# Window block of depthwise convolutions, feed-forward layers and focused linear attention

A Trainium2 kernel in raw Bass, and a series of changes to it. Each change is traced through the code, then its result is given.

Eight groups of four images pass through a depthwise convolution and feed-forward stage (m = 0 to 7), windowed focused linear attention, and a second such stage (m = 8 to 15). Each engine runs its own instruction stream: Tensor does all matmuls and transposes into eight PSUM banks, Scalar and Vector evacuate and transform them, GpSimd masks values by window, and Sync moves data to and from DRAM. Per-stage semaphores count upwards, so a wait for m + 1 or g + 1 names one item's completion, and they also guard the reuse of SBUF slots and PSUM banks. The attention result `x3` is written to DRAM by `bounce` and read back by `spread` in the row-shifted layout that the second convolution needs. Many Vector instructions that depend on one another are ordered by `link`, which marks and awaits `dve_step`; others await a stage semaphore.

## The inputs

The reference program's inputs, by name, type and shape:

~~~text
x: float32 [32, 64, 16, 16]
L0_conv_dw0_w: float32 [64, 1, 3, 3]
L0_conv_dw0_s: float32 [64]
L0_conv_dw0_b: float32 [64]
L0_conv_f0_w1: float32 [128, 64, 1, 1]
L0_conv_f0_s1: float32 [128]
L0_conv_f0_b1: float32 [128]
L0_conv_f0_w2: float32 [64, 128, 1, 1]
L0_conv_f0_s2: float32 [64]
L0_conv_f0_b2: float32 [64]
L0_conv_wq: float32 [64, 64]
L0_conv_wkv: float32 [128, 64]
L0_conv_pos: float32 [1, 49, 64]
L0_conv_scale_p: float32 [1, 1, 64]
L0_conv_dwc_w: float32 [16, 1, 5, 5]
L0_conv_dwc_b: float32 [16]
L0_conv_proj_w: float32 [64, 64]
L0_conv_proj_b: float32 [64]
L0_conv_dw1_w: float32 [64, 1, 3, 3]
L0_conv_dw1_s: float32 [64]
L0_conv_dw1_b: float32 [64]
L0_conv_f1_w1: float32 [128, 64, 1, 1]
L0_conv_f1_s1: float32 [128]
L0_conv_f1_b1: float32 [128]
L0_conv_f1_w2: float32 [64, 128, 1, 1]
L0_conv_f1_s2: float32 [64]
L0_conv_f1_b2: float32 [64]
~~~

## The kernel

This version passes the check below.

~~~python
from contextlib import ExitStack
import numpy as np
import concourse.bass as bass
from concourse import mybir
F32 = mybir.dt.float32
ALU = mybir.AluOpType
ACT = mybir.ActivationFunctionType
AX_X = mybir.AxisListType.X
B, C, HW, HID = 32, 64, 16, 128
NH, HD, WR = 4, 16, 7
PX = HW * HW
NG = 8
GP = 2
GC = GP * PX
TOK = WR * HW
NT = 5
NS = 2 * NT
TC = 2 * C
GAP = PX + HW
RING = 3
TILES = 4
EPS = 1e-6
CONSTS = [("ident", 128), ("mask_band", 128), ("mask_bot", 128), ("head_mask", NH),
          ("win_band", 3), ("win_bot", 6), ("pad_sum", 128)]
FIRST = [("eye3", 32), ("dw0w", 6), ("dw0s", 2), ("dw0b", 1), ("dw1w", 6), ("dw1s", 2), ("dw1b", 1),
         ("f0b1", 1), ("f0b2", 1), ("f1b1", 1), ("f1b2", 1), ("dwcb", 1), ("projb", 1), ("scale", C), ("pos", C)]
WEIGHTS = [("w1_0", 128), ("f0s1", 128), ("w2_0", C), ("f0s2", C), ("wqk", 128), ("wv", C),
           ("postok", 2 * C), ("proj", 128), ("w1_1", 128), ("f1s1", 128), ("w2_1", C), ("f1s2", C)]
def columns(table):
    at, out = 0, {}
    for name, n in table:
        out[name] = (at, at + n)
        at += n
    return out, at
CCOL, CTOT = columns(CONSTS)
FCOL, FTOT = columns(FIRST)
WCOL, WTOT = columns(WEIGHTS)
def shape_constants():
    c = np.zeros((128, CTOT), np.float32)
    def put(name):
        a, b = CCOL[name]
        return c[:, a:b]
    put("ident")[:] = np.eye(128)
    tok = np.arange(128)
    band_ok = tok < TOK
    wx = np.minimum(tok % HW // WR, 2)
    n_band = tok // HW * WR + tok % HW - WR * wx
    pair, low = tok // 64, tok % 64
    bot_ok = low >= 32
    n_bot = (low // HW - 2) * WR + tok % HW - WR * wx
    same = wx[:, None] == wx[None]
    put("mask_band")[:] = same & band_ok[:, None] & band_ok[None]
    put("mask_bot")[:] = same & bot_ok[:, None] & bot_ok[None] & (pair[:, None] == pair[None])
    put("head_mask")[:] = (tok[:, None] % C // HD) == np.arange(NH)[None]
    put("win_band")[:] = (wx[:, None] == np.arange(3)[None]) & band_ok[:, None]
    for j in range(2):
        put("win_bot")[:, 3 * j:3 * j + 3] = (wx[:, None] == np.arange(3)[None]) & (bot_ok & (pair == j))[:, None]
    n = np.arange(WR * WR)
    right, below = n % WR >= 2, n // WR >= 2
    for row, padding in ((TOK, right), (0, below), (1, right | below)):
        put("pad_sum")[0:WR * WR, row] = padding
    put("mask_band")[TOK] = band_ok & (wx == 2)
    put("mask_bot")[0] = bot_ok & (wx < 2)
    put("mask_bot")[1] = bot_ok & (wx == 2)
    return c, [np.where(ok, n_of, 0) for n_of, ok in ((n_band, band_ok), (n_bot, bot_ok))]
def window_matrix(w):
    t = np.zeros((TOK, HD, TOK), w.dtype)
    for y_out in range(WR):
        for x_out in range(HW):
            for dy in range(5):
                for dx in range(5):
                    y_in, x_in = y_out + dy - 2, x_out + dx - 2
                    if 0 <= y_in < WR and 0 <= x_in < HW and min(x_in // WR, 2) == min(x_out // WR, 2):
                        t[y_in * HW + x_in, :, y_out * HW + x_out] = w[:, 0, dy, dx]
    return t
class Count:
    def __init__(self, sem):
        self.sem, self.n = sem, 0
    def mark(self, ins):
        ins.then_inc(self.sem, 1)
        self.n += 1
        return self.n
def window_block_kernel(nc, x, first, weights, consts, matrix, x3_out, out):
    x_v = x.rearrange("(g i) (e c) h w -> g c (i e) (h w)", i=2 * GP, e=2)
    out_v = out.rearrange("(g j a) c h w -> g (a c) j (h w)", j=GP, a=2)
    with ExitStack() as ctx:
        def sb(name, *shape, dt=F32):
            return ctx.enter_context(nc.sbuf_tensor(name, list(shape), dt))
        def sem(name):
            return ctx.enter_context(nc.semaphore(name))
        ps = ctx.enter_context(nc.psum_tensor("ps", [128, 8 * 512], F32))
        def bank(k, n=1):
            return ps[:, 512 * k:512 * (k + n)]
        P_DW, P_H, P_QK, P_V = 0, 1, 3, 6
        cst = sb("cst", 128, CTOT)
        wts = sb("wts", 128, WTOT)
        fst = sb("fst", 128, FTOT)
        def cc(name, p=128):
            a, b = CCOL[name]
            return cst[0:p, a:b]
        def ww(name, p=128):
            a, b = WCOL[name]
            return wts[0:p, a:b]
        def ff(name, p=128):
            a, b = FCOL[name]
            return fst[0:p, a:b]
        ident = cc("ident")
        xr = sb("xr", 96, RING, 2 * TILES, GAP)
        x3 = sb("x3", 128, 2, GP, GAP)
        x1 = sb("x1", 128, 2, GC)
        hid = sb("hid", 128, 2, 2, GC)
        x2 = sb("x2", 128, NG, GC)
        dwr = sb("dwr", 96, 2, 2, 3)
        dwst = sb("dwst", 96, 2, 2, 3, 32)
        w1t = sb("w1t", 128, 2, 128)
        w2t = sb("w2t", 128, 2, C)
        wqk = sb("wqk_bd", 128, 4, C)
        projc = sb("projc", 128, 1)
        sp = sb("sp", 128, 8, C)
        inv = sb("inv", 128, C)
        etile = sb("etile", 128, C)
        pose = sb("pose", 128, NS, C)
        kpad = sb("kpad", 49, 6, C)
        kpn = sb("kpn", 49, 4)
        tqk = sb("tqk", 128, 2, NS, TC)
        kraw = sb("kraw", 128, NS, C)
        sq = sb("sq", 128, NS, TC)
        t3 = sb("t3", 128, 2, NS, TC)
        s6 = sb("s6", 128, NS, TC)
        nrm = sb("nrm", 128, 4, 20)
        foc = sb("foc", 128, 2, 20)
        kf = sb("kf", 128, NS, C)
        vband = sb("vband", 128, NG, 8, C)
        vbot = sb("vbot", 128, NG, 2, C)
        vmb = sb("vmb", 128, 3, 8, C)
        vmt = sb("vmt", 128, 6, 2, C)
        kv = sb("kv", 128, 18, C)
        den = sb("den", 128, 5, 40)
        q2 = sb("q2", 128, NS, C)
        qt = sb("qt", 128, GP, PX)
        y = sb("y", 128, NG, GC)
        tband = sb("tband", TOK, HD, TOK)
        tbot = sb("tbot", 128, HD, 32)
        fmband = sb("fmband", TOK, NG * 8, C)
        fmbot = sb("fmbot", 128, NG * 2, C)
        f_in, w1_in, w2_in, c_in, t_in = sem("f_in"), sem("w1_in"), sem("w2_in"), sem("c_in"), sem("t_in")
        xr_in = [sem(f"xr_in{k}") for k in range(RING)]
        zeroed, xr_zero = sem("zeroed"), sem("xr_zero")
        x3_ready, dw_ps, x1_ready = sem("x3_ready"), sem("dw_ps"), sem("x1_ready")
        h_ps, h_ready, f_ps, res_ready = sem("h_ps"), sem("h_ready"), sem("f_ps"), sem("res_ready")
        qk_ps, v_ps, tq_ready, kraw_ready, tk_ready = sem("qk_ps"), sem("v_ps"), sem("tq_ready"), sem("kraw_ready"), sem("tk_ready")
        sq_ready, t3_ready, s6_ready = sem("sq_ready"), sem("t3_ready"), sem("s6_ready")
        ratio_ready, foc_ready, kf_ready = sem("ratio_ready"), sem("foc_ready"), sem("kf_ready")
        v_ready, vm_ready = sem("v_ready"), sem("vm_ready")
        kv_ps, kv_ready, ks_ps, prod_ready, q2_ready = sem("kv_ps"), sem("kv_ready"), sem("ks_ps"), sem("prod_ready"), sem("q2_ready")
        qt_ps, qt_ready, y_ps, y_ready = sem("qt_ps"), sem("qt_ready"), sem("y_ps"), sem("y_ready")
        fm_ps, fm_ready = sem("fm_ps"), sem("fm_ready")
        tp_ps, ysum_ready, pj_ps = sem("tp_ps"), sem("ysum_ready"), sem("pj_ps")
        stored = sem("stored")
        exp_ready, ln_ready, pad_root, warmed = sem("exp_ready"), sem("ln_ready"), sem("pad_root"), sem("warmed")
        pads_ps, projc_read = sem("pads_ps"), sem("projc_read")
        abs_ready, u_ready, taps_ready, ffn_ready = sem("abs_ready"), sem("u_ready"), sem("taps_ready"), sem("ffn_ready")
        qk_ready, pad_ratio, pads_focused = sem("qk_ready"), sem("pad_ratio"), sem("pads_focused")
        x3_stored = sem("x3_stored")
        dve_step, pads_taken = sem("dve_step"), sem("pads_taken")
        FM_SLOTS = {4: [0, 1, 2, 3, 4], 8: [5, 6, 7, 8, 9]}
        FM_BANK = [1, 2, 1, 2, 1, 1, 2, 1, 2, 1]
        FM_PARTS = [2, 0, 1, 3, 4, 0, 2, 3, 1, 4]
        LAST = NG + 1
        AHEAD = 2
        FM_FIRST = 5
        DW_BANK = [0, 7] + [0] * 10 + [5, 6, 7, 0]
        def chunk(c):
            return c // 5, FM_PARTS[c]
        def chunks_before(n):
            return sum(len(chunks) for slot, chunks in FM_SLOTS.items() if slot < n)
        def dw_bank(m):
            return bank(DW_BANK[m])
        def turn_bank(g):
            return bank(1 if g < NG - 1 else 3)
        def project_bank(g):
            return bank(2 if g < NG - 1 else 4)
        def loads(m):
            return 48 * len(range(m % RING, m + 1, RING))
        block = ctx.enter_context(nc.Block())
        def taps_of(m, tile, dx):
            v = xr[:, m % RING, :, 0:PX]
            v = v.rearrange("p (j t) n -> p t j n", j=GP) if m < NG else v.rearrange("p (t j) n -> p t j n", j=GP)
            v = v[:, tile].rearrange("p j (h w) -> p j h w", w=HW)
            return v[:, :, :, max(dx, 0):HW + min(dx, 0)]
        @block.sync
        def _(eng):
            eng.dma_start(fst[:, :], first).then_inc(f_in, 16)
            def load(m):
                if m >= RING:
                    eng.wait_ge(dw_ps, m - RING + 1)
                at = xr[:, m % RING, :, :]
                eng.dma_start(at[32:64, :, 0:PX], x_v[m]).then_inc(xr_in[m % RING], 16)
                eng.dma_start(at[0:32, :, HW:PX], x_v[m][:, :, 0:PX - HW]).then_inc(xr_in[m % RING], 16)
                eng.dma_start(at[64:96, :, 0:PX - HW], x_v[m][:, :, HW:PX]).then_inc(xr_in[m % RING], 16)
            def bounce(g):
                eng.wait_ge(x3_ready, g + 1)
                eng.dma_start(x3_out[g], x3[:, g % 2, :, :].rearrange("p j n -> p (j n)")).then_inc(x3_stored, 16)
            def spread(g):
                m = NG + g
                eng.wait_ge(x3_stored, 16 * (g + 1))
                eng.wait_ge(dw_ps, m - RING + 1)
                at = xr[:, m % RING, :, :].rearrange("p (t j) n -> p t (j n)", j=GP)
                n = GP * GAP
                src = x3_out[g].rearrange("(t c) n -> c t n", c=32)
                eng.dma_start(at[32:64], src).then_inc(xr_in[m % RING], 16)
                eng.dma_start(at[0:32, :, HW:n], src[:, :, 0:n - HW]).then_inc(xr_in[m % RING], 16)
                eng.dma_start(at[64:96, :, 0:n - HW], src[:, :, HW:n]).then_inc(xr_in[m % RING], 16)
            def store(g):
                eng.wait_ge(res_ready, NG + g + 1)
                eng.dma_start(out_v[g], y[:, g, :].rearrange("p (j n) -> p j n", j=GP)).then_inc(stored, 16)
            half = WCOL["f0s2"][1]
            load(0)
            eng.dma_start(wts[:, 0:half], weights[:, 0:half]).then_inc(w1_in, 16)
            load(1)
            eng.dma_start(wts[:, half:WTOT], weights[:, half:WTOT]).then_inc(w2_in, 16)
            for m in range(2, NG):
                load(m)
            for g in range(NG):
                bounce(g)
                spread(g)
                if 1 <= g < 4:
                    store(g - 1)
            for g in range(3, NG):
                store(g)
            eng.wait_ge(stored, 16 * NG)
        @block.gpsimd
        def _(eng):
            eng.memset(x3[:, :, :, PX:GAP], 0.0).then_inc(zeroed, 1)
            eng.memset(wqk[:, :, :], 0.0).then_inc(zeroed, 1)
            eng.wait_ge(c_in, 16)
            def mask_band(g):
                eng.wait_ge(v_ready, 2 * (g + 1))
                if g >= 1:
                    eng.wait_ge(kv_ps, g)
                for w in range(3):
                    last = eng.tensor_scalar(vmb[:, w, :, :], vband[:, g, :, :], cc("win_band")[:, w:w + 1], 0.0,
                                             ALU.mult, ALU.add)
                last.then_inc(vm_ready, 1)
            def mask_bot(g):
                eng.wait_ge(v_ready, 2 * (g + 1))
                if g >= 1:
                    eng.wait_ge(kv_ps, g)
                for w in range(6):
                    last = eng.tensor_scalar(vmt[:, w, :, :], vbot[:, g, :, :], cc("win_bot")[:, w:w + 1], 0.0,
                                             ALU.mult, ALU.add)
                last.then_inc(vm_ready, 1)
            for g in range(NG):
                mask_bot(g)
                mask_band(g)
        @block.scalar
        def _(eng):
            def widened(m):
                s = m // NG
                eng.wait_ge(dw_ps, m + 1)
                if m >= 2:
                    eng.wait_ge(res_ready, m - 1)
                eng.activation(x1[:, m % 2, :], dw_bank(m), ACT.Identity, bias=ff(f"dw{s}b")).then_inc(x1_ready, 1)
            def hidden(m):
                s = m // NG
                for a in range(2):
                    eng.wait_ge(h_ps, 2 * m + a + 1)
                    if m >= 2 and a == 0:
                        eng.wait_ge(f_ps, m - 1)
                    eng.activation(hid[:, m % 2, a, :], bank(P_H + a), ACT.Relu,
                                   bias=ff(f"f{s}b1")).then_inc(h_ready, 1)
            def take_v(g):
                eng.wait_ge(v_ps, g + 1)
                src = ps[:, 512 * P_V:512 * P_V + 1024].rearrange("p (a n) -> p a n", a=2)
                eng.activation(vband[:, g, :, :].rearrange("p (t a) c -> p a t c", a=2),
                               src[:, :, 0:4 * C].rearrange("p a (t c) -> p a t c", c=C), ACT.Copy).then_inc(v_ready, 1)
                eng.activation(vbot[:, g, :, :], src[:, :, 4 * C:5 * C], ACT.Copy).then_inc(v_ready, 1)
            def squares(g):
                eng.wait_ge(tq_ready, g + 1)
                eng.wait_ge(tk_ready, g + 1)
                if g >= 1:
                    eng.wait_ge(ratio_ready, g)
                eng.activation(sq[:, :, :], tqk[:, g % 2, :, :], ACT.Square).then_inc(sq_ready, 1)
            def sixth(g):
                eng.wait_ge(t3_ready, g + 1)
                if g >= 1:
                    eng.wait_ge(ratio_ready, g)
                eng.activation(s6[:, :, :], t3[:, g % 2, :, :], ACT.Square).then_inc(s6_ready, 1)
            def ratio(g):
                eng.wait_ge(ratio_ready, g + 1)
                eng.activation(foc[:, g % 2, :], nrm[:, 3, :], ACT.Sqrt).then_inc(foc_ready, 1)
            def take_qt(g):
                eng.wait_ge(qt_ps, g + 1)
                eng.activation(qt[:, :, :], bank(P_V).rearrange("p (j n) -> p j n", j=GP), ACT.Copy).then_inc(qt_ready, 1)
            def take_kv(g):
                eng.wait_ge(kv_ps, g + 1)
                if g >= 1:
                    eng.wait_ge(y_ps, g)
                src = ps[:, 512 * P_QK:512 * P_QK + 1536].rearrange("p (k n) -> p k n", k=3)[:, :, 0:384]
                for h in range(NH):
                    last = eng.activation(kv[:, :, :].rearrange("p (k s) c -> p k (s c)", k=3)[:, :, h:384:NH],
                                          src[:, :, h:384:NH], ACT.Copy, scale=cc("head_mask")[:, h:h + 1])
                last.then_inc(kv_ready, 1)
            def take_y(g):
                eng.wait_ge(y_ps, g + 1)
                eng.activation(y[:, g, :], bank(P_V + 1), ACT.Copy).then_inc(y_ready, 1)
            def take_fm(c):
                eng.wait_ge(fm_ps, c + 1)
                half, part = chunk(c)
                if part < 4:
                    src = bank(FM_BANK[c])[0:TOK].rearrange("p (d s h) -> p s d h", d=4, h=NH)
                    dst = fmband[:, 32 * half:32 * half + 32, 16 * part:16 * part + 16]
                else:
                    src = bank(FM_BANK[c]).rearrange("p (d s h) -> p s d h", d=HD, h=NH)
                    dst = fmbot[:, 8 * half:8 * half + 8, :]
                eng.activation(dst.rearrange("p s (d h) -> p s d h", h=NH), src, ACT.Copy).then_inc(fm_ready, 1)
            eng.wait_ge(f_in, 16)
            eng.wait_ge(abs_ready, 1)
            eng.activation(sp[:, 1, :], sp[:, 0, :], ACT.Exp, scale=-1.0).then_inc(exp_ready, 1)
            eng.wait_ge(u_ready, 1)
            eng.activation(sp[:, 3, :], sp[:, 2, :], ACT.Ln).then_inc(ln_ready, 1)
            eng.wait_ge(w1_in, 16)
            eng.dma_start(cst[:, :], consts).then_inc(c_in, 16)
            widened(0)
            hidden(0)
            eng.wait_ge(pad_ratio, 1)
            eng.activation(kpn[:, 2:3], kpn[:, 3:4], ACT.Sqrt).then_inc(pad_root, 1)
            widened(1)
            hidden(1)
            squares(0)
            widened(2)
            sixth(0)
            hidden(2)
            take_v(0)
            ratio(0)
            widened(3)
            hidden(3)
            eng.dma_start(tband[:, :, :], matrix).then_inc(t_in, 16)
            eng.dma_start(tbot[32:64, :, :], matrix[0:32, :, 0:32]).then_inc(t_in, 16)
            eng.dma_start(tbot[96:128, :, :], matrix[0:32, :, 0:32]).then_inc(t_in, 16)
            eng.wait_ge(c_in, 16)
            for n in range(2, LAST):
                g1, g2 = n - 1, n - 2
                squares(g1)
                take_kv(g2)
                widened(n + AHEAD)
                sixth(g1)
                take_v(g1)
                hidden(n + AHEAD)
                take_qt(g2)
                ratio(g1)
                for k in FM_SLOTS.get(n, []):
                    take_fm(k)
                take_y(g2)
            widened(LAST + AHEAD)
            take_kv(NG - 1)
            take_qt(NG - 1)
            hidden(LAST + AHEAD)
            take_y(NG - 1)
            for m in range(LAST + AHEAD + 1, 2 * NG):
                widened(m)
                hidden(m)
        @block.tensor
        def _(eng):
            def conv(m):
                s = m // NG
                eng.wait_ge(xr_in[m % RING], loads(m))
                if m == 0:
                    eng.wait_ge(xr_zero, 2)
                elif m == 2:
                    eng.wait_ge(res_ready, 1)
                elif 2 < m < 12:
                    eng.wait_ge(res_ready, m)
                elif m == 12:
                    eng.wait_ge(kv_ready, NG)
                elif m == 13:
                    eng.wait_ge(qt_ready, NG)
                elif m == 14:
                    eng.wait_ge(y_ready, NG)
                elif m == 15:
                    eng.wait_ge(res_ready, 12)
                for dx in (0, -1, 1):
                    for tile in range(TILES):
                        dst = dw_bank(m)[32 * tile:32 * tile + 32].rearrange("p (r w) -> p r w", w=HW)
                        last = eng.matmul(dst[:, :, max(-dx, 0):HW - max(dx, 0)], dwst[:, s, tile % 2, dx + 1, :],
                                          taps_of(m, tile, dx), start=(dx == 0), stop=(dx == 1))
                last.then_inc(dw_ps, 1)
            def ffn1(m):
                s = m // NG
                eng.wait_ge(x1_ready, m + 1)
                if m >= 1:
                    eng.wait_ge(h_ready, 2 * m)
                n = m - AHEAD
                if n > min(FM_SLOTS):
                    eng.wait_ge(fm_ready, chunks_before(n))
                if FM_FIRST <= n < LAST:
                    eng.wait_ge(x3_ready, n - FM_FIRST + 1)
                elif n == LAST:
                    eng.wait_ge(x3_ready, 7)
                for a in range(2):
                    p = slice(64 * a, 64 * a + 64)
                    eng.matmul(bank(P_H + a), w1t[p, s, :], x1[p, m % 2, :], start=True, stop=True).then_inc(h_ps, 1)
            def ffn2(m):
                s = m // NG
                for a in range(2):
                    eng.wait_ge(h_ready, 2 * m + a + 1)
                    last = eng.matmul(dw_bank(m)[64 * a:64 * a + 64], w2t[:, s, :], hid[:, m % 2, a, :], start=True, stop=True)
                last.then_inc(f_ps, 1)
            def project_qk(g):
                if g == 0:
                    eng.wait_ge(qk_ready, 1)
                eng.wait_ge(res_ready, g + 1)
                if g == 1:
                    eng.wait_ge(kraw_ready, 1)
                    eng.wait_ge(tq_ready, 1)
                if g >= 2:
                    eng.wait_ge(kv_ready, g - 1)
                for t in range(4):
                    at = PX * (t % 2) + TOK * (t // 2)
                    for a in range(2):
                        p = slice(64 * a, 64 * a + 64)
                        o = 512 * (P_QK + a) + TC * t
                        eng.matmul(ps[:, o:o + TC], x2[p, g, at:at + 128], wqk[p, 2 * a:2 * a + 2, :],
                                   start=True, stop=True)
                for j in range(GP):
                    at, o = PX * j + PX - 64, 512 * (P_QK + 2)
                    last = eng.matmul(ps[64 * j:64 * j + 64, o:o + 2 * TC], x2[:, g, at:at + 64],
                                      wqk[:, :, :].rearrange("p s c -> p (s c)"), start=True, stop=True)
                last.then_inc(qk_ps, 1)
            def pad_sums():
                eng.wait_ge(c_in, 16)
                eng.wait_ge(v_ready, 2)
                eng.wait_ge(pads_focused, 1)
                eng.matmul(bank(7)[:, 447:448], ww("proj"), ff("dwcb"), start=True, stop=True)
                eng.matmul(bank(7)[:, 448:512], cc("pad_sum", 49), kpad[:, 5, :], start=True, stop=True).then_inc(pads_ps, 1)
            def project_v(g):
                if g == 0:
                    eng.wait_ge(res_ready, 2)
                if g >= 1:
                    eng.wait_ge(prod_ready, g)
                for t in range(4):
                    at = PX * (t % 2) + TOK * (t // 2)
                    for a in range(2):
                        p = slice(64 * a, 64 * a + 64)
                        o = 512 * (P_V + a) + C * t
                        eng.matmul(ps[:, o:o + C], x2[p, g, at:at + 128], ww("wv")[p], start=True, stop=True)
                for j in range(GP):
                    at = PX * j + PX - 64
                    for a in range(2):
                        p = slice(64 * a, 64 * a + 64)
                        o = 512 * (P_V + a) + 4 * C
                        last = eng.matmul(ps[64 * j:64 * j + 64, o:o + C], x2[p, g, at:at + 64], ww("wv")[p],
                                          start=True, stop=True)
                last.then_inc(v_ps, 1)
            def key_value(g):
                eng.wait_ge(kf_ready, g + 1)
                eng.wait_ge(vm_ready, 2 * (g + 1))
                if g + 1 < NG:
                    eng.wait_ge(kraw_ready, g + 2)
                    eng.wait_ge(tq_ready, g + 2)
                for t in range(4):
                    b, j = divmod(t, 2)
                    for a in range(2):
                        o = 512 * (P_QK + j) + 192 * b
                        eng.matmul(ps[64 * a:64 * a + 64, o:o + 192], kf[:, 4 * a + t, :],
                                   vmb[:, :, 2 * t + a, :], start=True, stop=True)
                for a in range(2):
                    o = 512 * (P_QK + 2)
                    last = eng.matmul(ps[64 * a:64 * a + 64, o:o + 384], kf[:, 8 + a, :],
                                      vmt[:, :, a, :], start=True, stop=True)
                last.then_inc(kv_ps, 1)
            def key_sum(g):
                eng.wait_ge(kf_ready, g + 1)
                eng.wait_ge(v_ready, 2 * (g + 1))
                if g == 0:
                    eng.wait_ge(projc_read, 1)
                    eng.wait_ge(pads_taken, 1)
                if g >= 1:
                    eng.wait_ge(qt_ready, g)
                    eng.wait_ge(y_ready, g)
                o = 512 * P_V
                eng.matmul(ps[:, o:o + 512], cc("mask_band"), kf[:, 0:8, :].rearrange("p s c -> p (s c)"), start=True, stop=True)
                eng.matmul(ps[:, o + 512:o + 640], cc("mask_bot"), kf[:, 8:10, :].rearrange("p s c -> p (s c)"),
                           start=True, stop=True).then_inc(ks_ps, 1)
            def turn_q(g):
                eng.wait_ge(q2_ready, g + 1)
                eng.wait_ge(v_ready, 2 * min(g + 2, NG))
                v = bank(P_V).rearrange("p (j n) -> p j n", j=GP)
                eng.transpose(v[:, :, PX - 64:PX], q2[:, 8:10, :].rearrange("p s c -> p (s c)"), ident)
                for t in range(4):
                    b, j = divmod(t, 2)
                    last = eng.transpose(v[:, j, TOK * b:TOK * b + TOK], q2[0:TOK, 2 * t:2 * t + 2, :].rearrange("p s c -> p (s c)"), cc("ident", TOK)[:, 0:TOK])
                last.then_inc(qt_ps, 1)
            def attend(g):
                eng.wait_ge(kv_ready, g + 1)
                eng.wait_ge(qt_ready, g + 1)
                for j in range(GP):
                    for wy in range(3):
                        for wx in range(3):
                            slot = (6 * j + 3 * wy + wx if wy < 2 else 12 + 3 * j + wx)
                            ry, rx = slice(WR * wy, min(WR * wy + WR, HW)), slice(WR * wx, min(WR * wx + WR, HW))
                            for a in range(2):
                                p = slice(64 * a, 64 * a + 64)
                                src = qt[p, j, :].rearrange("p (h w) -> p h w", w=HW)[:, ry, rx]
                                dst = ps[p, 512 * (P_V + 1) + PX * j:512 * (P_V + 1) + PX * j + PX]
                                dst = dst.rearrange("p (h w) -> p h w", w=HW)[:, ry, rx]
                                last = eng.matmul(dst, kv[p, slot, :], src, start=True, stop=True)
                last.then_inc(y_ps, 1)
            def window_conv(c):
                half, part = chunk(c)
                if c == 0:
                    eng.wait_ge(t_in, 48)
                same = [k for k in range(c) if FM_BANK[k] == FM_BANK[c]]
                if same:
                    eng.wait_ge(fm_ready, same[-1] + 1)
                eng.wait_ge(v_ready, 8 * (half + 1))
                gs = slice(4 * half, 4 * half + 4)
                out_ps = bank(FM_BANK[c])
                if part < 4:
                    for d in range(4):
                        dc = 4 * part + d
                        last = eng.matmul(out_ps[0:TOK, 128 * d:128 * d + 128], tband[:, dc, :],
                                          vband[0:TOK, gs, :, NH * dc:NH * dc + NH].rearrange("p g s h -> p (g s) h"),
                                          start=True, stop=True)
                else:
                    for dc in range(HD):
                        for p in (slice(32, 64), slice(96, 128)):
                            last = eng.matmul(out_ps[p, 32 * dc:32 * dc + 32], tbot[p, dc, :],
                                              vbot[p, gs, :, NH * dc:NH * dc + NH].rearrange("p g s h -> p (g s) h"),
                                              start=True, stop=True)
                last.then_inc(fm_ps, 1)
            def turn_fm(g):
                if g < 4:
                    eng.wait_ge(fm_ready, chunks_before(g + FM_FIRST))
                    eng.wait_ge(h_ready, 2 * (g + FM_FIRST + AHEAD))
                elif g == NG - 1:
                    eng.wait_ge(kv_ready, NG)
                else:
                    eng.wait_ge(fm_ready, 10)
                    eng.wait_ge(h_ready, 22)
                if g >= 1:
                    eng.wait_ge(ysum_ready, g)
                v = turn_bank(g).rearrange("p (j n) -> p j n", j=GP)
                eng.transpose(v[:, :, PX - 64:PX], fmbot[:, 2 * g:2 * g + 2, :].rearrange("p s c -> p (s c)"), ident)
                for t in range(4):
                    b, j = divmod(t, 2)
                    s = 8 * g + 2 * t
                    last = eng.transpose(v[:, j, TOK * b:TOK * b + TOK],
                                         fmband[:, s:s + 2, :].rearrange("p s c -> p (s c)"), cc("ident", TOK)[:, 0:TOK])
                last.then_inc(tp_ps, 1)
            def project(g):
                eng.wait_ge(ysum_ready, g + 1)
                if g >= 1:
                    eng.wait_ge(x3_ready, g)
                eng.matmul(project_bank(g), ww("proj"), y[:, g, :],
                           start=True, stop=True).then_inc(pj_ps, 1)
            eng.wait_ge(zeroed, 2)
            zeros = wqk[:, :, :].rearrange("p s c -> p (s c)")
            for k in range(7):
                last = eng.matmul(bank(P_H + 1)[:, 0:256], zeros[:, 0:128], zeros, start=True, stop=True)
            last.then_inc(warmed, 1)
            eng.wait_ge(taps_ready, 1)
            conv(0)
            eng.wait_ge(ffn_ready, 1)
            ffn1(0)
            conv(1)
            ffn2(0)
            ffn1(1)
            eng.wait_ge(w2_in, 16)
            project_qk(0)
            ffn2(1)
            conv(2)
            project_qk(1)
            ffn1(2)
            project_v(0)
            ffn2(2)
            pad_sums()
            conv(3)
            ffn1(3)
            ffn2(3)
            for n in range(2, LAST):
                g1, g2, c = n - 1, n - 2, n - FM_FIRST
                if n > 2:
                    project_qk(g1)
                if 0 <= c:
                    turn_fm(c)
                key_sum(g2)
                key_value(g2)
                conv(n + AHEAD)
                if 0 <= c:
                    project(c)
                project_v(g1)
                ffn1(n + AHEAD)
                turn_q(g2)
                ffn2(n + AHEAD)
                for k in FM_SLOTS.get(n, []):
                    window_conv(k)
                attend(g2)
            turn_fm(4)
            key_sum(7)
            project(4)
            conv(11)
            turn_fm(5)
            key_value(7)
            project(5)
            turn_fm(6)
            turn_q(7)
            project(6)
            ffn1(11)
            attend(7)
            conv(12)
            ffn2(11)
            turn_fm(7)
            ffn1(12)
            project(7)
            for m in range(12, 2 * NG - 1):
                conv(m + 1)
                ffn2(m)
                ffn1(m + 1)
            ffn2(2 * NG - 1)
        @block.vector
        def _(eng):
            step = Count(dve_step)
            def link(ins):
                eng.wait_ge(dve_step, step.mark(ins))
            def spread_taps(s):
                link(eng.tensor_tensor(dwr[:, s, :, :], ff(f"dw{s}w", 96).rearrange("p (e x) -> p e x", e=2),
                                       ff(f"dw{s}s", 96).unsqueeze(2).broadcast_to([96, 2, 3]), ALU.mult))
                link(eng.tensor_scalar(dwr[32:64, s, :, 1], dwr[32:64, s, :, 1], 1.0, None, ALU.add))
                return eng.tensor_tensor(dwst[:, s, :, :, :].rearrange("p e x c -> p (e x) c"),
                                         ff("eye3", 96).unsqueeze(1).broadcast_to([96, 6, 32]),
                                         dwr[:, s, :, :].rearrange("p e x -> p (e x)").unsqueeze(2).broadcast_to([96, 6, 32]),
                                         ALU.mult)
            def residual(m):
                s, g = divmod(m, NG)
                eng.wait_ge(f_ps, m + 1)
                eng.wait_ge(x1_ready, m + 1)
                dst = x2[:, g, :] if s == 0 else y[:, g, :]
                eng.scalar_tensor_tensor(dst, dw_bank(m), ff(f"f{s}b2"), x1[:, m % 2, :], ALU.add, ALU.add)\
                   .then_inc(res_ready, 1)
            def qk_src():
                return ps[:, 512 * P_QK:512 * P_QK + NS * TC].rearrange("p (s n) -> p s n", s=NS)
            def q_t(g):
                eng.wait_ge(qk_ps, g + 1)
                if g >= 2:
                    eng.wait_ge(t3_ready, g - 1)
                eng.scalar_tensor_tensor(tqk[:, g % 2, :, 0:C], qk_src()[:, :, 0:C], 0.0,
                                         etile[:, :].unsqueeze(1).broadcast_to([128, NS, C]), ALU.max, ALU.add)\
                   .then_inc(tq_ready, 1)
            def k_raw(g):
                eng.wait_ge(qk_ps, g + 1)
                if g >= 1:
                    eng.wait_ge(tk_ready, g)
                eng.tensor_tensor(kraw[:, :, :], qk_src()[:, :, C:TC], pose[:, :, :], ALU.add).then_inc(kraw_ready, 1)
            def k_t(g):
                eng.wait_ge(kraw_ready, g + 1)
                if g >= 2:
                    eng.wait_ge(t3_ready, g - 1)
                    eng.wait_ge(sq_ready, g - 1)
                eng.scalar_tensor_tensor(tqk[:, g % 2, :, C:TC], kraw[:, :, :], 0.0,
                                         etile[:, :].unsqueeze(1).broadcast_to([128, NS, C]), ALU.max, ALU.add)\
                   .then_inc(tk_ready, 1)
            def cubes(g):
                eng.wait_ge(sq_ready, g + 1)
                eng.wait_ge(tk_ready, g + 1)
                eng.tensor_tensor(t3[:, g % 2, :, :], sq[:, :, :], tqk[:, g % 2, :, :], ALU.mult).then_inc(t3_ready, 1)
            def norm2(g):
                eng.wait_ge(sq_ready, g + 1)
                step.mark(eng.tensor_reduce(nrm[:, 0, :], sq[:, :, :].rearrange("p s (k c) -> p (s k) c", c=C), AX_X, ALU.add))
            def norm6(g):
                eng.wait_ge(s6_ready, g + 1)
                link(eng.tensor_reduce(nrm[:, 1, :], s6[:, :, :].rearrange("p s (k c) -> p (s k) c", c=C), AX_X, ALU.add))
                link(eng.reciprocal(nrm[:, 2, :], nrm[:, 1, :]))
                eng.tensor_tensor(nrm[:, 3, :], nrm[:, 0, :], nrm[:, 2, :], ALU.mult).then_inc(ratio_ready, 1)
            def ratio_of(g, qk, n):
                f = foc[:, g % 2, :].rearrange("p (s k) -> p s k", k=2)[:, :, qk]
                return f.unsqueeze(2).broadcast_to([128, NS, n])
            def k_focus(g):
                eng.wait_ge(foc_ready, g + 1)
                if g >= 1:
                    eng.wait_ge(kv_ps, g)
                f = ratio_of(g, 1, C)
                for p, slots in ((slice(0, TOK), slice(0, 8)), (slice(32, 64), slice(8, 10)), (slice(64, 128), slice(8, 10))):
                    last = eng.tensor_tensor(kf[p, slots, :], t3[p, g % 2, slots, C:TC], f[p, slots], ALU.mult)
                last.then_inc(kf_ready, 1)
            def q_dot(g):
                eng.wait_ge(ks_ps, g + 1)
                o = 512 * P_V
                eng.tensor_tensor(q2[:, :, :], ps[:, o:o + NS * C].rearrange("p (s c) -> p s c", s=NS),
                                  t3[:, g % 2, :, 0:C], ALU.mult).then_inc(prod_ready, 1)
            def q_sum(g):
                eng.wait_ge(prod_ready, g + 1)
                step.mark(eng.tensor_reduce(den[:, 0, :], q2[:, :, :].rearrange("p s (h c) -> p (s h) c", c=HD), AX_X, ALU.add))
                step.sum = step.n
            def q_scale(g):
                eng.wait_ge(dve_step, step.sum)
                fq = ratio_of(g, 0, NH)
                def by_head(k):
                    return den[:, k, :].rearrange("p (s h) -> p s h", s=NS)
                link(eng.tensor_tensor(by_head(1), by_head(0), fq, ALU.mult))
                link(eng.tensor_scalar(den[:, 2, :], den[:, 1, :], EPS, None, ALU.add))
                link(eng.reciprocal(den[:, 3, :], den[:, 2, :]))
                step.mark(eng.tensor_tensor(by_head(4), by_head(3), fq, ALU.mult))
                step.den = step.n
            def q_final(g):
                eng.wait_ge(dve_step, step.den)
                if g >= 1:
                    eng.wait_ge(qt_ps, g)
                r = den[:, 4, :].unsqueeze(2).broadcast_to([128, NS * NH, HD])
                for a in range(2):
                    eng.tensor_tensor(q2[:, a:8:2, :].rearrange("p s (h c) -> p s h c", c=HD),
                                      t3[:, g % 2, 4 * a:4 * a + 4, 0:C].rearrange("p s (h c) -> p s h c", c=HD),
                                      r[:, 16 * a:16 * a + 16, :].rearrange("p (s h) c -> p s h c", h=NH), ALU.mult)
                eng.tensor_tensor(q2[:, 8:10, :].rearrange("p s (h c) -> p s h c", c=HD),
                                  t3[:, g % 2, 8:10, 0:C].rearrange("p s (h c) -> p s h c", c=HD),
                                  r[:, 32:40, :].rearrange("p (s h) c -> p s h c", h=NH), ALU.mult).then_inc(q2_ready, 1)
            def add_fm(g):
                eng.wait_ge(tp_ps, g + 1)
                eng.wait_ge(y_ready, g + 1)
                eng.tensor_tensor(y[:, g, :], y[:, g, :], turn_bank(g), ALU.add).then_inc(ysum_ready, 1)
            def attended(g):
                m = NG + g
                eng.wait_ge(pj_ps, g + 1)
                if g == 0:
                    eng.wait_ge(zeroed, 1)
                elif g >= 2:
                    eng.wait_ge(x3_stored, 16 * (g - 1))
                eng.scalar_tensor_tensor(x3[:, g % 2, :, 0:PX], project_bank(g).rearrange("p (j n) -> p j n", j=GP),
                                         projc[:, 0:1], x2[:, g, :].rearrange("p (j n) -> p j n", j=GP),
                                         ALU.add, ALU.add).then_inc(x3_ready, 1)
            eng.memset(xr[0:32, :, :, 0:HW], 0.0).then_inc(xr_zero, 1)
            eng.memset(xr[64:96, :, :, PX - HW:PX], 0.0).then_inc(xr_zero, 1)
            def scale_ffn(s):
                eng.tensor_tensor(w1t[:, s, :], ww(f"w1_{s}"), ww(f"f{s}s1"), ALU.mult)
                eng.tensor_tensor(w2t[:, s, :], ww(f"w2_{s}"), ww(f"f{s}s2"), ALU.mult).then_inc(ffn_ready, 1)
            eng.wait_ge(f_in, 16)
            spread_taps(0).then_inc(taps_ready, 1)
            link(eng.tensor_scalar(sp[:, 4, :], ff("scale"), -1.0, None, ALU.mult))
            eng.tensor_tensor(sp[:, 0, :], ff("scale"), sp[:, 4, :], ALU.max).then_inc(abs_ready, 1)
            eng.wait_ge(exp_ready, 1)
            eng.tensor_scalar(sp[:, 2, :], sp[:, 1, :], 1.0, None, ALU.add).then_inc(u_ready, 1)
            eng.wait_ge(u_ready, 1)
            link(eng.tensor_scalar(sp[:, 5, :], sp[:, 2, :], 1.0, None, ALU.subtract))
            link(eng.tensor_scalar(sp[:, 6, :], sp[:, 5, :], 0.0, None, ALU.is_equal))
            link(eng.tensor_tensor(sp[:, 5, :], sp[:, 5, :], sp[:, 6, :], ALU.add))
            link(eng.reciprocal(sp[:, 5, :], sp[:, 5, :]))
            link(eng.tensor_tensor(sp[:, 5, :], sp[:, 5, :], sp[:, 1, :], ALU.mult))
            eng.wait_ge(w1_in, 16)
            scale_ffn(0)
            eng.wait_ge(ln_ready, 1)
            link(eng.tensor_tensor(sp[:, 6, :], sp[:, 3, :], sp[:, 6, :], ALU.add))
            link(eng.tensor_tensor(sp[:, 6, :], sp[:, 6, :], sp[:, 5, :], ALU.mult))
            link(eng.scalar_tensor_tensor(sp[:, 7, :], ff("scale"), 0.0, sp[:, 6, :], ALU.max, ALU.add))
            link(eng.reciprocal(inv[:, :], sp[:, 7, :]))
            link(eng.tensor_scalar(etile[:, :], inv[:, :], EPS, None, ALU.mult))
            link(eng.tensor_tensor(kpad[:, 0, :], ff("pos", 49), inv[0:49, :], ALU.mult))
            link(eng.tensor_scalar(kpad[:, 1, :], ff("pos", 49), 0.0, EPS, ALU.max, ALU.add))
            link(eng.tensor_tensor(kpad[:, 2, :], kpad[:, 1, :], inv[0:49, :], ALU.mult))
            link(eng.tensor_tensor(kpad[:, 3, :], kpad[:, 2, :], kpad[:, 2, :], ALU.mult))
            link(eng.tensor_reduce(kpn[:, 0:1], kpad[:, 3, :], AX_X, ALU.add))
            link(eng.tensor_tensor(kpad[:, 4, :], kpad[:, 2, :], kpad[:, 3, :], ALU.mult))
            link(eng.tensor_tensor(kpad[:, 3, :], kpad[:, 4, :], kpad[:, 4, :], ALU.mult))
            link(eng.tensor_reduce(kpn[:, 1:2], kpad[:, 3, :], AX_X, ALU.add))
            link(eng.reciprocal(kpn[:, 1:2], kpn[:, 1:2]))
            eng.tensor_tensor(kpn[:, 3:4], kpn[:, 0:1], kpn[:, 1:2], ALU.mult).then_inc(pad_ratio, 1)
            eng.wait_ge(warmed, 1)
            eng.wait_ge(w2_in, 16)
            for a in range(2):
                p = slice(64 * a, 64 * a + 64)
                last = eng.tensor_tensor(wqk[p, 2 * a:2 * a + 2, :], ww("wqk")[p].rearrange("p (s c) -> p s c", s=2),
                                         inv[p].unsqueeze(1).broadcast_to([64, 2, C]), ALU.mult)
            last.then_inc(qk_ready, 1)
            residual(0)
            for kind, slots in ((0, slice(0, 8)), (1, slice(8, 10))):
                n = slots.stop - slots.start
                link(eng.tensor_tensor(pose[:, slots, :], ww("postok")[:, C * kind:C * kind + C].unsqueeze(1).broadcast_to([128, n, C]),
                                       inv[:, :].unsqueeze(1).broadcast_to([128, n, C]), ALU.mult))
            eng.wait_ge(pad_root, 1)
            eng.tensor_scalar(kpad[:, 5, :], kpad[:, 4, :], kpn[:, 2:3], None, ALU.mult).then_inc(pads_focused, 1)
            k_raw(0)
            q_t(0)
            k_t(0)
            residual(1)
            cubes(0)
            norm2(0)
            k_raw(1)
            q_t(1)
            k_t(1)
            residual(2)
            norm6(0)
            eng.wait_ge(pads_ps, 1)
            eng.tensor_tensor(projc[:, :], bank(7)[:, 447:448], ff("projb"), ALU.add).then_inc(projc_read, 1)
            eng.tensor_copy(kf[96:128, 0:8, :], bank(7)[96:128, 448:512].unsqueeze(1).broadcast_to([32, 8, C]))
            eng.tensor_copy(kf[0:32, 8:10, :], bank(7)[0:32, 448:512].unsqueeze(1).broadcast_to([32, 2, C])).then_inc(pads_taken, 1)
            eng.wait_ge(pads_taken, 1)
            k_focus(0)
            residual(3)
            for n in range(2, LAST):
                g1, g2, c = n - 1, n - 2, n - FM_FIRST
                if n > 2:
                    k_raw(g1)
                    q_t(g1)
                    k_t(g1)
                if 0 <= c:
                    add_fm(c)
                if n == 3:
                    spread_taps(1).then_inc(taps_ready, 1)
                    scale_ffn(1)
                q_dot(g2)
                q_sum(g2)
                cubes(g1)
                if 0 <= c:
                    attended(c)
                q_scale(g2)
                q_final(g2)
                norm2(g1)
                norm6(g1)
                k_focus(g1)
                residual(n + AHEAD)
            add_fm(4)
            q_dot(7)
            q_sum(7)
            q_scale(7)
            attended(4)
            q_final(7)
            add_fm(5)
            attended(5)
            add_fm(6)
            attended(6)
            residual(11)
            add_fm(7)
            attended(7)
            for m in range(12, 2 * NG):
                residual(m)
def kernel(**inputs):
    import concourse.bacc as bacc
    from concourse.bass_utils import run_bass_kernel_spmd
    f = {k.replace("L0_conv_", ""): np.ascontiguousarray(v) for k, v in inputs.items()}
    dt = f["x"].dtype
    consts, tokens = shape_constants()
    order = np.arange(C).reshape(NH, HD).T.ravel()
    w, first = np.zeros((128, WTOT), dt), np.zeros((128, FTOT), dt)
    def put(name, value, times=1):
        a, b = WCOL[name] if name in WCOL else FCOL[name]
        value = value.reshape(value.shape[0], -1)
        for k in range(times):
            n = value.shape[0]
            (w if name in WCOL else first)[n * k:n * k + n, a:a + value.shape[1]] = value
    put("eye3", np.eye(32, dtype=dt), 3)
    for s in range(2):
        put(f"dw{s}w", f[f"dw{s}_w"].reshape(2, 32, 3, 3).transpose(2, 1, 0, 3).reshape(96, 6))
        put(f"dw{s}s", np.ascontiguousarray(f[f"dw{s}_s"].reshape(2, 32).T), 3)
        put(f"dw{s}b", f[f"dw{s}_b"], 2)
        put(f"f{s}b1", f[f"f{s}_b1"])
        put(f"f{s}b2", f[f"f{s}_b2"], 2)
        put(f"f{s}s1", f[f"f{s}_s1"][None], 128)
        put(f"f{s}s2", f[f"f{s}_s2"][None], 128)
        put(f"w1_{s}", f[f"f{s}_w1"].reshape(HID, C).T, 2)
        put(f"w2_{s}", f[f"f{s}_w2"].reshape(C, HID).T)
    put("scale", f["scale_p"].reshape(1, C), 128)
    put("dwcb", np.concatenate([f["dwc_b"][order[i] % HD:order[i] % HD + 1] for i in range(C)]), 2)
    put("projb", f["proj_b"], 2)
    pos = f["pos"].reshape(WR * WR, C)
    put("pos", pos)
    put("postok", np.concatenate([pos[n] for n in tokens], axis=1))
    put("wqk", np.concatenate([f["wq"], f["wkv"][:C]]).T, 2)
    put("wv", f["wkv"][C:][order].T, 2)
    proj = np.zeros((2, C, 2, C), dt)
    for a in range(2):
        proj[a, :, a] = f["proj_w"][:, order].T
    put("proj", proj.reshape(128, 128))
    nc = bacc.Bacc("TRN2", target_bir_lowering=False, num_devices=1)
    arrays = {"in_x": f["x"], "in_first": first, "in_weights": w, "in_consts": consts, "in_matrix": window_matrix(f["dwc_w"])}
    aps = [nc.dram_tensor(n, a.shape, mybir.dt.from_np(a.dtype), kind="ExternalInput").ap() for n, a in arrays.items()]
    out = nc.dram_tensor("out", f["x"].shape, F32, kind="ExternalOutput").ap()
    x3_out = nc.dram_tensor("x3_out", (NG, 128, GP * GAP), F32, kind="Internal").ap()
    window_block_kernel(nc, *aps, x3_out, out)
    r = run_bass_kernel_spmd(nc, [arrays], core_ids=[0])
    return r.results[0]["out"]
~~~

## The check

Each version is built for the chip and then run in the instruction-level simulator with its race detector on. The run must end, and the outputs must be finite and agree with the reference within bounds. A version can fail by a data race (a PSUM bank conflict among them), a semaphore race, a deadlock, NaN or inf, wrong values, a read of memory that it has not written, or a refusal by the build. The simulator fills memory that was never written with NaN and refuses most reads of bytes that still belong to an earlier tile.

## Change 1, to the kernel above

~~~diff
--- before.py
+++ after.py
@@ -327,11 +327,12 @@
             eng.activation(kpn[:, 2:3], kpn[:, 3:4], ACT.Sqrt).then_inc(pad_root, 1)
             widened(1)
             hidden(1)
+            take_v(0)
             squares(0)
             widened(2)
             sixth(0)
             hidden(2)
-            take_v(0)
+            take_v(1)
             ratio(0)
             widened(3)
             hidden(3)
@@ -341,17 +342,23 @@
             eng.wait_ge(c_in, 16)
             for n in range(2, LAST):
                 g1, g2 = n - 1, n - 2
+                if n > 2:
+                    take_v(g1)
                 squares(g1)
+                sixth(g1)
                 take_kv(g2)
                 widened(n + AHEAD)
-                sixth(g1)
-                take_v(g1)
-                hidden(n + AHEAD)
                 take_qt(g2)
-                ratio(g1)
-                for k in FM_SLOTS.get(n, []):
-                    take_fm(k)
-                take_y(g2)
+                if n in FM_SLOTS:
+                    for k in FM_SLOTS[n]:
+                        take_fm(k)
+                    ratio(g1)
+                    take_y(g2)
+                    hidden(n + AHEAD)
+                else:
+                    hidden(n + AHEAD)
+                    ratio(g1)
+                    take_y(g2)
             widened(LAST + AHEAD)
             take_kv(NG - 1)
             take_qt(NG - 1)
@@ -367,16 +374,14 @@
                 eng.wait_ge(xr_in[m % RING], loads(m))
                 if m == 0:
                     eng.wait_ge(xr_zero, 2)
-                elif m == 2:
-                    eng.wait_ge(res_ready, 1)
-                elif 2 < m < 12:
+                elif 2 <= m < 12:
                     eng.wait_ge(res_ready, m)
                 elif m == 12:
                     eng.wait_ge(kv_ready, NG)
                 elif m == 13:
                     eng.wait_ge(qt_ready, NG)
                 elif m == 14:
-                    eng.wait_ge(y_ready, NG)
+                    eng.wait_ge(prod_ready, NG)
                 elif m == 15:
                     eng.wait_ge(res_ready, 12)
                 for dx in (0, -1, 1):
~~~

The change moves `take_v`, `sixth`, `ratio`, `take_fm` and `hidden` to other places in the Scalar stream and rewrites the waits of `conv` at m = 2 and m = 14. Two things are to be checked: whether the `v_ps` counts awaited by `take_v(0)` and `take_v(1)` are reachable without any Scalar instruction queued behind them, and whether `conv(14)` writes bank 7 only after `take_y(7)` has read it.

The Scalar stream now runs `hidden(1)`, `take_v(0)`, `squares(0)`, `widened(2)`. `take_v(0)` awaits the `v_ps` increment of `project_v(0)`, which Tensor issues after `conv(2)`, `project_qk(1)` and `ffn1(2)`. The first two get through: `res_ready` 2 comes from `residual(1)`, which needs `f_ps` and `x1_ready` at 2. `ffn1(2)` then meets `eng.wait_ge(x1_ready, m + 1)` with 3. `widened(0)` and `widened(1)` have raised 2; the third increment is `widened(2)`, queued behind `take_v(0)`. Scalar waits for Tensor's `project_v(0)` and Tensor waits for Scalar's `widened(2)`, so the circle is closed.

`take_v(1)` holds a second such fault: `project_v(1)` stands behind `ffn1(3)`, which needs `widened(3)`, queued after `take_v(1)`. Scalar never leaves `take_v(0)`, so that one is not reached.

For bank 7, `take_y(7)` raises `y_ready` to 8, `add_fm(7)` awaits that, and `project(7)` awaits `ysum_ready` 8. `conv(14)` follows `project(7)` on Tensor, so this place is ordered even with the wait on `prod_ready`.

Verdict: it deadlocks.

Result: the version deadlocked.

~~~text
DeadlockException: Deadlock detected!
simulate(): machine quiescent with 16 timeline(s) still parked — deadlock:
  Core 0: ACT waits for PE, PE waits for ACT.
  Core 0: ACT is stuck at I-288 (Activation, kernel.py:275): v_ps (Sem118) is 0 and must be >= 1. PE I-706 (Matm
~~~

## Change 2, to the kernel above

~~~diff
--- before.py
+++ after.py
@@ -23,7 +23,7 @@
 CONSTS = [("ident", 128), ("mask_band", 128), ("mask_bot", 128), ("head_mask", NH),
           ("win_band", 3), ("win_bot", 6), ("pad_sum", 128)]
 FIRST = [("eye3", 32), ("dw0w", 6), ("dw0s", 2), ("dw0b", 1), ("dw1w", 6), ("dw1s", 2), ("dw1b", 1),
-         ("f0b1", 1), ("f0b2", 1), ("f1b1", 1), ("f1b2", 1), ("dwcb", 1), ("projb", 1), ("scale", C), ("pos", C)]
+         ("f0b1", 1), ("f0b2", 1), ("f1b1", 1), ("f1b2", 1), ("dwcb", 1), ("projb", 1), ("scale", C), ("pos", C), ("mid", 3), ("mids", 1)]
 WEIGHTS = [("w1_0", 128), ("f0s1", 128), ("w2_0", C), ("f0s2", C), ("wqk", 128), ("wv", C),
            ("postok", 2 * C), ("proj", 128), ("w1_1", 128), ("f1s1", 128), ("w2_1", C), ("f1s2", C)]
 def columns(table):
@@ -106,7 +106,9 @@
             return fst[0:p, a:b]
         ident = cc("ident")
         xr = sb("xr", 96, RING, 2 * TILES, GAP)
-        x3 = sb("x3", 128, 2, GP, GAP)
+        x3 = sb("x3", 128, 3, GP, GAP)
+        part = sb("part", 128, 2, GC)
+        mid = sb("mid", 128, 3)
         x1 = sb("x1", 128, 2, GC)
         hid = sb("hid", 128, 2, 2, GC)
         x2 = sb("x2", 128, NG, GC)
@@ -169,6 +171,7 @@
         LAST = NG + 1
         AHEAD = 2
         FM_FIRST = 5
+        TAPPED = 12
         DW_BANK = [0, 7] + [0] * 10 + [5, 6, 7, 0]
         def chunk(c):
             return c // 5, FM_PARTS[c]
@@ -200,7 +203,7 @@
                 eng.dma_start(at[64:96, :, 0:PX - HW], x_v[m][:, :, HW:PX]).then_inc(xr_in[m % RING], 16)
             def bounce(g):
                 eng.wait_ge(x3_ready, g + 1)
-                eng.dma_start(x3_out[g], x3[:, g % 2, :, :].rearrange("p j n -> p (j n)")).then_inc(x3_stored, 16)
+                eng.dma_start(x3_out[g], x3[:, g % 3, :, :].rearrange("p j n -> p (j n)")).then_inc(x3_stored, 16)
             def spread(g):
                 m = NG + g
                 eng.wait_ge(x3_stored, 16 * (g + 1))
@@ -358,7 +361,6 @@
             hidden(LAST + AHEAD)
             take_y(NG - 1)
             for m in range(LAST + AHEAD + 1, 2 * NG):
-                widened(m)
                 hidden(m)
         @block.tensor
         def _(eng):
@@ -379,6 +381,17 @@
                     eng.wait_ge(y_ready, NG)
                 elif m == 15:
                     eng.wait_ge(res_ready, 12)
+                if m >= TAPPED:
+                    for dx, col, n in ((-1, 15, 1), (1, 0, 1), (-1, 1, 14), (1, 1, 14)):
+                        for tile in range(TILES):
+                            dst = dw_bank(m)[32 * tile:32 * tile + 32].rearrange("p (r w) -> p r w", w=HW)
+                            src = xr[:, m % RING, :, 0:PX].rearrange("p (t j) n -> p t j n", j=GP)
+                            src = src[:, tile].rearrange("p j (h w) -> p j h w", w=HW)
+                            last = eng.matmul(dst[:, :, col:col + n], dwst[:, s, tile % 2, dx + 1, :],
+                                              src[:, :, :, col + dx:col + dx + n],
+                                              start=(n == 1 or dx == -1), stop=(n == 1 or dx == 1))
+                    last.then_inc(dw_ps, 1)
+                    return
                 for dx in (0, -1, 1):
                     for tile in range(TILES):
                         dst = dw_bank(m)[32 * tile:32 * tile + 32].rearrange("p (r w) -> p r w", w=HW)
@@ -723,11 +736,24 @@
                 eng.wait_ge(pj_ps, g + 1)
                 if g == 0:
                     eng.wait_ge(zeroed, 1)
-                elif g >= 2:
-                    eng.wait_ge(x3_stored, 16 * (g - 1))
-                eng.scalar_tensor_tensor(x3[:, g % 2, :, 0:PX], project_bank(g).rearrange("p (j n) -> p j n", j=GP),
+                elif g >= 3:
+                    eng.wait_ge(x3_stored, 16 * (g - 2))
+                eng.scalar_tensor_tensor(x3[:, g % 3, :, 0:PX], project_bank(g).rearrange("p (j n) -> p j n", j=GP),
                                          projc[:, 0:1], x2[:, g, :].rearrange("p (j n) -> p j n", j=GP),
                                          ALU.add, ALU.add).then_inc(x3_ready, 1)
+            def tap_middle(g):
+                src = x3[:, g % 3, :, 0:PX]
+                dst = part[:, g % 2, :].rearrange("p (j n) -> p j n", j=GP)
+                link(eng.tensor_scalar(dst, src, mid[:, 1:2], ff("dw1b"), ALU.mult, ALU.add))
+                link(eng.scalar_tensor_tensor(dst[:, :, HW:PX], src[:, :, 0:PX - HW], mid[:, 0:1], dst[:, :, HW:PX],
+                                              ALU.mult, ALU.add))
+                step.mark(eng.scalar_tensor_tensor(dst[:, :, 0:PX - HW], src[:, :, HW:PX], mid[:, 2:3], dst[:, :, 0:PX - HW],
+                                                   ALU.mult, ALU.add))
+                step.part = step.n
+            def summed(m):
+                eng.wait_ge(dw_ps, m + 1)
+                eng.wait_ge(dve_step, step.part)
+                eng.tensor_tensor(x1[:, m % 2, :], dw_bank(m), part[:, m % 2, :], ALU.add).then_inc(x1_ready, 1)
             eng.memset(xr[0:32, :, :, 0:HW], 0.0).then_inc(xr_zero, 1)
             eng.memset(xr[64:96, :, :, PX - HW:PX], 0.0).then_inc(xr_zero, 1)
             def scale_ffn(s):
@@ -805,6 +831,8 @@
                     add_fm(c)
                 if n == 3:
                     spread_taps(1).then_inc(taps_ready, 1)
+                    link(eng.tensor_scalar(mid[:, :], ff("mid"), ff("mids"), None, ALU.mult))
+                    link(eng.tensor_scalar(mid[:, 1:2], mid[:, 1:2], 1.0, None, ALU.add))
                     scale_ffn(1)
                 q_dot(g2)
                 q_sum(g2)
@@ -827,11 +855,21 @@
             attended(5)
             add_fm(6)
             attended(6)
+            tap_middle(4)
+            summed(12)
             residual(11)
             add_fm(7)
+            tap_middle(5)
             attended(7)
-            for m in range(12, 2 * NG):
-                residual(m)
+            summed(13)
+            residual(12)
+            tap_middle(6)
+            summed(14)
+            residual(13)
+            tap_middle(7)
+            summed(15)
+            residual(14)
+            residual(15)
 def kernel(**inputs):
     import concourse.bacc as bacc
     from concourse.bass_utils import run_bass_kernel_spmd
@@ -846,6 +884,8 @@
         for k in range(times):
             n = value.shape[0]
             (w if name in WCOL else first)[n * k:n * k + n, a:a + value.shape[1]] = value
+    put("mid", f["dw1_w"].reshape(C, 9)[:, 1::3], 2)
+    put("mids", np.ascontiguousarray(f["dw1_s"].reshape(C, 1)), 2)
     put("eye3", np.eye(32, dtype=dt), 3)
     for s in range(2):
         put(f"dw{s}w", f[f"dw{s}_w"].reshape(2, 32, 3, 3).transpose(2, 1, 0, 3).reshape(96, 6))
~~~

From `conv(12)` on, `conv` computes only the side-column taps, while `tap_middle` and `summed` add the middle column and bias on the Vector engine, with three `x3` slots. Two things are to be checked: whether the four `start`/`stop` passes leave every column of `dw_bank(m)` with exactly its own taps, and whether each `dw_ps` count `summed` awaits is reachable without later Vector work.

Each row of `dw_bank(m)` has 16 columns, and each tile owns one 32-partition quadrant. Pass one writes column 15 from source column 14, pass two column 0 from source 1, both with `start`. Pass three writes columns 1 to 14 from 0 to 13 with `start`; pass four adds 2 to 15 without it. The Trainium skill's page "PSUM — Partial Sum Buffer" states that a starting matmul clears the bank's written-bits in its quadrant but not the data. Columns 15 and 0 therefore keep their sums, and pass four finds the bits of 1 to 14 set and adds.

`summed(12)` needs `conv(12)`, behind `ffn1(11)`, which awaits `x3_ready` 7 from `attended(6)`. `conv(13)` stands behind `project(7)` and `ffn1(12)`, served by `add_fm(7)` and `summed(12)`. `conv(14)` stands behind `ffn1(13)`, served by `summed(13)`. `conv(15)` needs `summed(14)`, `residual(11)` and, for its data, `attended(7)`. Every one of these precedes the waiting `summed` on Vector. `attended(7)` overwrites slot 1 after `tap_middle(4)` has read it.

Verdict: it passes the check.

Result: the version passed the check.

## Change 3, on top of change 2

~~~diff
--- before.py
+++ after.py
@@ -831,8 +831,6 @@
                     add_fm(c)
                 if n == 3:
                     spread_taps(1).then_inc(taps_ready, 1)
-                    link(eng.tensor_scalar(mid[:, :], ff("mid"), ff("mids"), None, ALU.mult))
-                    link(eng.tensor_scalar(mid[:, 1:2], mid[:, 1:2], 1.0, None, ALU.add))
                     scale_ffn(1)
                 q_dot(g2)
                 q_sum(g2)
~~~

The change deletes the two Vector instructions at n == 3 that scale `mid` by `mids` and add one to its centre column. Two things are to be checked: whether every element of `mid` that `tap_middle` reads has been written beforehand, and whether the `dve_step` targets kept in `step` still match the increments that the remaining instructions make.

`tap_middle(4)` opens with `link(eng.tensor_scalar(dst, src, mid[:, 1:2], ff("dw1b"), ALU.mult, ALU.add))`, and its next two instructions read `mid[:, 0:1]` and `mid[:, 2:3]`. `mid` is an SBUF tensor of its own, made by `mid = sb("mid", 128, 3)`. The host's `put("mid", ...)` fills columns of `first`, which the Sync DMA places in `fst`; those are reached as `ff("mid")`, at other bytes. The first deleted line carried the scaled product from `fst` into all three columns of `mid`, and the second rewrote column 1. Without them the first multiplier of `tap_middle(4)` comes from memory that was never written. On a chip it would be whatever those bytes held, so the middle taps would be wrong there too.

`link` is `eng.wait_ge(dve_step, step.mark(ins))`, and `mark` attaches one increment and adds one to `n` together. Two deleted calls remove two increments and lower every later target by two. `step.sum`, `step.den` and `step.part` copy `step.n` after marking, so the counts agree and Vector does arrive at the read.

Verdict: it reads memory that it has not written, or goes out of bounds.

Result: the version read memory that it had not written, or went out of bounds.

~~~text
RuntimeError: Attempt to read data for sbuf tensor mid (id: 12) accessed memory that's uninitialized
~~~

## Change 4, on top of change 2

~~~diff
--- before.py
+++ after.py
@@ -855,21 +855,11 @@
             attended(5)
             add_fm(6)
             attended(6)
-            tap_middle(4)
-            summed(12)
             residual(11)
             add_fm(7)
-            tap_middle(5)
             attended(7)
-            summed(13)
-            residual(12)
-            tap_middle(6)
-            summed(14)
-            residual(13)
-            tap_middle(7)
-            summed(15)
-            residual(14)
-            residual(15)
+            for m in range(12, 2 * NG):
+                residual(m)
 def kernel(**inputs):
     import concourse.bacc as bacc
     from concourse.bass_utils import run_bass_kernel_spmd
@@ -884,8 +874,6 @@
         for k in range(times):
             n = value.shape[0]
             (w if name in WCOL else first)[n * k:n * k + n, a:a + value.shape[1]] = value
-    put("mid", f["dw1_w"].reshape(C, 9)[:, 1::3], 2)
-    put("mids", np.ascontiguousarray(f["dw1_s"].reshape(C, 1)), 2)
     put("eye3", np.eye(32, dtype=dt), 3)
     for s in range(2):
         put(f"dw{s}w", f[f"dw{s}_w"].reshape(2, 32, 3, 3).transpose(2, 1, 0, 3).reshape(96, 6))
~~~

The change replaces the tail's `tap_middle`, `summed` and `residual` calls with a loop of `residual(m)` and drops the host's packing of `mid` and `mids`. Two things are to be checked: whether some instruction still raises `x1_ready` to the counts that `ffn1` and `residual` await from m = 12, and whether `x1` still receives the middle-column taps and bias that the tapped `conv` omits.

`x1_ready` is raised by `widened` on Scalar and `summed` on Vector. Scalar calls `widened(0)` to `widened(3)`, `widened(n + AHEAD)` for m = 4 to 10, and `widened(LAST + AHEAD)` for m = 11: twelve increments. In the version it starts from, the closing Scalar loop runs `hidden(m)` alone, and increments 13 to 16 came from the four `summed` calls that are now removed.

On Tensor, `ffn1(12)` executes `eng.wait_ge(x1_ready, m + 1)` with 13 against 12. `project(7)` is queued behind it, so `pj_ps` stays at 7 and Vector halts in `attended(7)`. `bounce(7)` then lacks the eighth `x3_ready`, and `hidden(12)` lacks the `h_ps` of `ffn1(12)`. All of them wait on Tensor, whose own count has lost its producer.

The tapped `conv` leaves only side taps in `dw_bank(m)`; the middle taps and `ff("dw1b")` reached `x1` through `tap_middle` and `summed`. At m = 12 `x1[:, 0, :]` still holds the output of `widened(10)`. That is a second fault, but the wait in `ffn1(12)` precedes its matmuls, so the missing count stops the kernel first.

Verdict: it deadlocks.

Result: the version deadlocked.

~~~text
DeadlockException: Deadlock detected!
simulate(): machine quiescent with 5 timeline(s) still parked — deadlock:
  Core 0: PE is stuck at I-1810 (EventSemaphore, just before kernel.py:415): x1_ready (Sem112) is 12 and must be >= 13. Everything found on this core that adds to it has run; ACT I-548 (Activation, kernel.py:266) is the last in program order.
  Core 0: ACT is stuck at I-565 (EventSemaphore, just before kernel.py:273): h_ps (Sem113) is 24 and must be >= 25. PE I-1811 (Matmult, kernel.py:415) would add 1, but comes 1 instruction after I-1810, where PE is stuck; 7 more instructions would add to it.
[cut]
~~~

## Change 5, on top of change 2

~~~diff
--- before.py
+++ after.py
@@ -164,6 +164,7 @@
         abs_ready, u_ready, taps_ready, ffn_ready = sem("abs_ready"), sem("u_ready"), sem("taps_ready"), sem("ffn_ready")
         qk_ready, pad_ratio, pads_focused = sem("qk_ready"), sem("pad_ratio"), sem("pads_focused")
         x3_stored = sem("x3_stored")
+        x3_back = [sem(f"x3_back{k}") for k in range(3)]
         dve_step, pads_taken = sem("dve_step"), sem("pads_taken")
         FM_SLOTS = {4: [0, 1, 2, 3, 4], 8: [5, 6, 7, 8, 9]}
         FM_BANK = [1, 2, 1, 2, 1, 1, 2, 1, 2, 1]
@@ -206,7 +207,10 @@
                 eng.dma_start(x3_out[g], x3[:, g % 3, :, :].rearrange("p j n -> p (j n)")).then_inc(x3_stored, 16)
             def spread(g):
                 m = NG + g
-                eng.wait_ge(x3_stored, 16 * (g + 1))
+                if g < 5:
+                    eng.wait_ge(x3_stored, 16 * (g + 1))
+                else:
+                    eng.wait_ge(x3_back[g - 5], 16)
                 eng.wait_ge(dw_ps, m - RING + 1)
                 at = xr[:, m % RING, :, :].rearrange("p (t j) n -> p t (j n)", j=GP)
                 n = GP * GAP
@@ -225,7 +229,8 @@
             for m in range(2, NG):
                 load(m)
             for g in range(NG):
-                bounce(g)
+                if g < 5:
+                    bounce(g)
                 spread(g)
                 if 1 <= g < 4:
                     store(g - 1)
@@ -355,12 +360,19 @@
                 for k in FM_SLOTS.get(n, []):
                     take_fm(k)
                 take_y(g2)
+            def write_back(g):
+                eng.wait_ge(x3_ready, g + 1)
+                eng.dma_start(x3_out[g], x3[:, g % 3, :, :].rearrange("p j n -> p (j n)")).then_inc(x3_back[g - 5], 16)
             widened(LAST + AHEAD)
             take_kv(NG - 1)
             take_qt(NG - 1)
+            write_back(5)
+            write_back(6)
             hidden(LAST + AHEAD)
             take_y(NG - 1)
-            for m in range(LAST + AHEAD + 1, 2 * NG):
+            hidden(LAST + AHEAD + 1)
+            write_back(7)
+            for m in range(LAST + AHEAD + 2, 2 * NG):
                 hidden(m)
         @block.tensor
         def _(eng):
~~~

The change issues the last three `x3` to `x3_out` transfers from the Scalar queue through `write_back`, each with its own `x3_back` semaphore that `spread` awaits. Two things are to be checked: whether each `x3_ready` count awaited by `write_back` is reachable without Scalar work queued behind it, and whether the `x3_stored` counts awaited by `attended` still cover every transfer out of the slot it overwrites.

`write_back(5)` and `write_back(6)` follow `take_qt(7)` on Scalar and await `x3_ready` 6 and 7, raised by `attended(5)` and `attended(6)` after `project(5)` and `project(6)`. Those need `y_ready` up to 7, from `take_y(6)` at n = 8, and `h_ready` 22, from `hidden(10)`; both stand ahead on Scalar. `write_back(7)` awaits 8, from `attended(7)` after `project(7)`. Scalar's share in that is `take_y(7)` for `add_fm(7)` and `hidden(11)` for `ffn2(11)` and `ffn1(12)`, also ahead, while `summed(12)` runs on Vector. Every count is reachable.

`bounce` now runs for g = 0 to 4, so `x3_stored` ends at 80. From g = 3, `attended(g)` overwrites the slot of g - 3 and awaits 16 × (g - 2): 16, 32, 48, 64, 80, which covers transfers 0 to g - 3. `spread(g)` awaits its full count before the next `bounce` is issued, so one transfer at a time feeds that semaphore; the Trainium skill's page "DMA: Bandwidth & Descriptors" states that only the full 16 means all data has landed. The slots filled at g = 5, 6 and 7 are their last contents.

Verdict: it passes the check.

Result: the version passed the check.
